# A change to a kernel

A Trainium2 kernel in raw Bass. Each change is traced through the code before it is run; then its result is given, and at the end why.

## The inputs

From the reference program:

~~~python
kernel_name = 'mk_seq_postln_d2_jaxref_r4_7f6b8a'
~~~

The reference program's inputs, by name, type and shape:

~~~text
L0_attn_x: float32 [2, 1024, 512]
L0_attn_wq: float32 [512, 512]
L0_attn_wk: float32 [512, 512]
L0_attn_wv: float32 [512, 512]
L0_attn_wo: float32 [512, 512]
L0_attn_lambda_q1: float32 [16]
L0_attn_lambda_k1: float32 [16]
L0_attn_lambda_q2: float32 [16]
L0_attn_lambda_k2: float32 [16]
L0_attn_subln_w: float32 [32]
L0_ffn_gate_w: int32 [2048, 512]
L0_ffn_gate_scale: float32 [2048]
L0_ffn_up_w: int32 [2048, 512]
L0_ffn_up_scale: float32 [2048]
L0_ffn_down_w: int32 [512, 2048]
L0_ffn_down_scale: float32 [512]
L1_attn_Wq: float32 [512, 512]
L1_attn_Wk: float32 [128, 512]
L1_attn_Wv: float32 [128, 512]
L1_attn_Wo: float32 [512, 512]
L1_attn_lambda_q1: float32 [16]
L1_attn_lambda_k1: float32 [16]
L1_attn_lambda_q2: float32 [16]
L1_attn_lambda_k2: float32 [16]
L1_attn_ln_w: float32 [32]
L1_ffn_weight: float32 [512, 512]
L1_ffn_scale_weight: float32 [512]
L1_ffn_bias: float32 [512]
~~~

## The kernel

This version passes the check below. Parts that the changes do not touch are left out, as marked.

~~~python
import math
from contextlib import ExitStack
import concourse.bass as bass
from concourse import mybir
F32 = mybir.dt.float32
BF16 = mybir.dt.bfloat16
I32 = mybir.dt.int32
F32R = mybir.dt.float32r
ALU = mybir.AluOpType
ACT = mybir.ActivationFunctionType
AX = mybir.AxisListType
ds = bass.ds
P = 128
B, T, D = 2, 1024, 512
TOK = B * T
KD = D // P
CH = 512
NCH = TOK // CH
NT = TOK // P
HD = 16
VD = 2 * HD
NH = D // VD
# ... lines 23 to 28 left out
SROWS = len(Q_PART) * HD
FROWS = SROWS + 2
HALF = P // 2
STACK_LOADS = 2 * (len(Q_PART) + len(K_PART))
KT = T // P
QC = T // CH
QPC = CH // P
HEADS = B * NH
# ... lines 37 to 40 left out
H_SIZE = GROUP_BUFFERS * GT * CH
WRITTEN_OUT = 6
GW = KD * GT * P
# ... lines 44 to 47 left out
PRING = 4
RING = 3
PAIR_RING = 4
SUM_LAG = 2
# ... lines 52 to 56 left out
class Layer:
    def __init__(self, name, k_dims, v_dims, causal, pattern, first_pairs, copied_after):
        self.name, self.k_dims, self.v_dims, self.causal = name, k_dims, v_dims, causal
        self.k_heads = 2 if k_dims == D else 1
        self.q_tiles, self.k_tiles = D // P, k_dims // P
# ... lines 62 to 65 left out
        self.steps = [(qc, kt, max(0, kt - QPC * qc) * P if causal else 0)
                      for qc in range(QC) for kt in range(QPC * (qc + 1) if causal else KT)]
        self.pairs = []
        for qt in range(KT):
            keys = (qt + 1) * P if causal else T
            for kc in range(-(-keys // CH)):
                self.pairs.append((qt, kc, min(CH, keys - kc * CH), causal and kc == qt // QPC))
        self.masking = [u for u, x in enumerate(self.pairs) if x[3]]
        self.qc_last = [max(s for s, x in enumerate(self.steps) if x[0] == qc) for qc in range(QC)]
        self.pattern, self.first_pairs, self.copied_after = pattern, first_pairs, copied_after
        self.items = self.projections() + self.heads()
# ... lines 77 to 88 stand in the diff
        for c in range(NCH):
            work += [("unit", c * MT + m) for m in range(MT)] + [("values", c * QPC + t) for t in range(QPC)]
        out, at, shift_at = [], 0, None
        start = MT + QPC + EARLY_UNITS - 1 + LOAD_SLOTS
        for i, item in enumerate(work):
            out.append(item)
            if shift_at == i:
                out.append(("shift", 0))
            while i >= start and at * (len(work) - start) < self.first_pairs * (i + 1 - start):
                out.append(("pair", *divmod(at, len(self.pairs))))
                at += 1
                if at == len(self.pairs):
                    shift_at = i + 1
# ... lines 102 to 129 stand in the diff
    def masked_before(self, n, u):
        at = self.masking.index(u)
        return (n, self.masking[at - 1]) if at else (n - 1, self.masking[-1])
    def v_column(self, n):
        tile = (n // NH) * KT
        col = (n % NH) * VD if self.v_dims == D else ((n % NH) // (NH // KV_HEADS)) * VD
# ... lines 136 to 144 stand in the diff
        self.offset = -(-nc.sbuf_base // SBUF_ALIGN) * SBUF_ALIGN
        self.whole = ctx.enter_context(nc.sbuf_tensor(name, [P, size], F32))
    def taken_by(self, user, shape, dtype, at=0):
        return self.nc.alloc_sbuf_tensor_at(f"{self.name}_{user}", shape, dtype, offset=self.offset + 4 * at)
class Split:
# ... lines 150 to 153 left out
def product(pe, out, terms, start=True, stop=True):
    passes = [x for lhs, rhs in terms for x in ((lhs.hi, rhs.hi), (lhs.hi, rhs.lo), (lhs.lo, rhs.hi))]
    for i, (lhs, rhs) in enumerate(passes):
        last = pe.matmul(out, lhs, rhs, start=start and i == 0, stop=stop and i == len(passes) - 1)
    return last
def wait_from_first(engine, semaphore, count):
    if not isinstance(count, int) or count > 0:
        engine.wait_ge(semaphore, count)
def attention_phase(nc, L, xT, q_parts_d, k_parts_d, v_sb, attn_area, w_first, neg_lambda, C, early_q, early_k, loads, w_d=None,
                    x_stage=None, xT_d=None):
    S, U, KH, MT = len(L.steps), len(L.pairs), L.k_heads, L.q_tiles + L.k_tiles
    PAIRS = HEADS // 2
    widths = [D, L.k_dims, L.v_dims]
    first_load = xT_d is not None
    attn = attn_area.whole
    with ExitStack() as ctx:
        sb = lambda n, s, d: ctx.enter_context(nc.sbuf_tensor(f"{L.name}_{n}", s, d))
        ps = lambda n, s, d: ctx.enter_context(nc.psum_tensor(f"{L.name}_{n}", s, d))
        sem = lambda n: ctx.enter_context(nc.semaphore(f"{L.name}_{n}"))
        w_at = [KD * sum(widths[:i]) for i in range(3)]
        staged = [attn_area.whole[:, w_first + at:w_first + at + KD * x].rearrange("p (k n) -> p k n", k=KD)
                  for at, x in zip(w_at, widths)]
        w_area = Area(ctx, nc, f"{L.name}_w_hi", max(KD * sum(widths), PRING * 2 * CH + CH + 2 * QPC * VD))
        w = [Split(w_area.taken_by(f"w{n}", [P, KD, x], F32R, at),
                   attn_area.taken_by(f"{L.name}_w{n}_lo", [P, KD, x], F32R, w_first + at))
             for n, at, x in zip("qkv", w_at, widths)]
        part = [[sb(f"part{r}{i}", [P, CH], F32R) for i in range(PARTS)] for r in range(PART_BUFFERS)]
        q = [early_q] + [xT.hi[:, 2 * (i % 2):2 * (i % 2) + 2, (i // 2) * T:(i // 2 + 1) * T] for i in range(PAIR_RING)]
# ... lines 182 to 188 stand in the diff
        shift = sb("shift", [P, 2 * KT], F32)
        shift_rows = [sb(f"shift_rows{i}", [2 * KT, P], F32R) for i in range(2)]
# ... lines 191 to 197 stand in the diff
        p_out = p_work[:, 4, :]
        p_ring = ps("p_ring", [P, RING, CH], F32)
        w_in = x_in = 3 * [None]
        if first_load:
            w_in, x_in = [None, sem("w_in1"), sem("w_in2")], [None] + [sem(f"x_in{c}") for c in range(1, NCH)]
# ... lines 203 to 207 left out
        q_in = [sem(f"q_in{i}") for i in range(PAIR_RING + 1)]
        shift_in = sem("shift_in")
        ready = sem("ready")
        scored, exped, masked, summed, out_copied = (sem("scored"), sem("exped"), sem("masked"), sem("summed"),
                                                     sem("out_copied"))
        filled, freed = sem("filled"), sem("freed")
        shift_made, shift_copied = sem("shift_made"), sem("shift_copied")
        out_recip, out_kept = sem("out_recip"), sem("out_kept")
        loaded = sem("loaded")
        block = ctx.enter_context(nc.Block())
        jobs = [(staged[0][:, i, :], w[0][:, i, :], None) for i in range(KD)]
        if first_load:
            jobs += [(x_stage[:, i, 0:CH], xT[:, i, 0:CH], None) for i in range(KD)]
# ... lines 221 to 223 left out
        def slot(p):
            return 1 + (p - 1) % PAIR_RING if p else 0
        def pair_loaded(p):
            uses = (p - 1) // PAIR_RING + 1 if p else 1
            return 16 * (2 * KH + STACK_LOADS * uses)
        def diagonal(s):
            qc, kt, _ = L.steps[s]
            return L.causal and kt >= QPC * qc
        def selected(n, s):
            return n * sum(diagonal(i) for i in range(S)) + sum(diagonal(i) for i in range(s + 1))
        @block.sync
        def _(sp):
            def load(p):
                i = slot(p)
                if p == 0:
# ... lines 239 to 245 stand in the diff
                for sub in range(2):
                    for at in range(len(Q_PART)):
                        rows = slice(HALF * sub + at * HD, HALF * sub + (at + 1) * HD)
                        kept = slice(Q_PART[at] * HD, (Q_PART[at] + 1) * HD)
                        first = 4 * p + sub
                        sp.dma_start(q[i][rows, :, :].bitcast(F32), q_parts_d[first:first + 3:2, kept, :].rearrange("s r t -> r s t")
                                     ).then_inc(q_in[i], 16)
                        kept = slice(K_PART[at] * HD, (K_PART[at] + 1) * HD)
                        heads = slice(first, first + 3, 2) if KH == 2 else slice(p, p + 1)
                        sp.dma_start(k[i][rows, :, :].bitcast(F32), k_parts_d[heads, kept, :].rearrange("s r t -> r s t")
                                     ).then_inc(q_in[i], 16)
                    if p <= PAIR_RING:
                        for h in range(KH):
                            sp.dma_start(k[i][HALF * sub + SROWS:HALF * sub + FROWS, h, :].bitcast(F32),
                                         ones_rows[:, :].bitcast(F32)).then_inc(q_in[i], 16)
            def shift_row(n):
                sp.wait_ge(shift_copied, 2 * (n + 1))
                for sub in range(2):
                    for i in range(2):
                        row = HALF * sub + SROWS + i
                        sp.dma_start(q[slot(n // 2)][row:row + 1, n % 2, :].bitcast(F32),
                                     shift_rows[i][sub * KT:(sub + 1) * KT, :].bitcast(F32)).then_inc(shift_in, 16)
            def load_w(i):
                sp.dma_start(staged[i], w_d[i].rearrange("(k p) n -> p k n", p=P)).then_inc(w_in[i], 16)
            def load_x(c):
                cols = slice(c * CH, (c + 1) * CH)
                sp.dma_start(x_stage[:, :, cols], xT_d.rearrange("(k p) n -> p k n", p=P)[:, :, cols]
                             ).then_inc(x_in[c], 16)
            def store(u):
                c, m = L.tile[u]
                dst, mm, dims = (q_parts_d, m, D) if m < L.q_tiles else (k_parts_d, m - L.q_tiles, L.k_dims)
                first = (c // QC) * (dims // HD) + mm * (P // HD)
                sp.wait_ge(part_lo, u + 1)
                for i in range(PARTS):
                    sp.dma_start(dst[first:first + P // HD, i * HD:(i + 1) * HD, (c % QC) * CH:(c % QC + 1) * CH],
                                 part[u % PART_BUFFERS][i][:, :].bitcast(F32)).then_inc(stored[u % PART_BUFFERS], 16)
            def wait_stored(units):
                for r in range(PART_BUFFERS):
                    sp.wait_ge(stored[r], 16 * PARTS * len(range(r, units, PART_BUFFERS)))
# ... lines 285 to 289 left out
            for what, *at in L.items:
                if what == "unit":
# ... lines 292 to 296 left out
                elif what == "values" and at[0] in (NT // B - 1, NT // B + QPC - 1):
                    load(1 + at[0] // (NT // B))
                elif what == "score":
# ... lines 300 to 305 left out
            for n in range(1, HEADS):
                shift_row(n)
                if n >= 4 and n % 2 == 0 and n // 2 - 1 + PAIR_RING < PAIRS:
                    load(n // 2 - 1 + PAIR_RING)
            sp.wait_ge(shift_in, 64 * HEADS)
        @block.gpsimd
        def _(pool):
            pool.memset(ones_rows[:, :].bitcast(F32), 1.0).then_inc(ready, 1)
            if L.causal:
                pool.memset(mask[:, :], 0.0).then_inc(mask_made, 1)
                pool.wait_ge(mask_made, 1)
                pool.affine_select(out=mask[:, CH - P:CH], in_=mask[:, CH - P:CH], compare_op=ALU.is_ge, fill=MASKED,
                                   base=0, pattern=[[-1, P]], channel_multiplier=1).then_inc(mask_made, 1)
            if first_load:
                for c in range(1, NCH):
                    pool.wait_ge(x_in[c], 16)
                    for i in range(KD):
                        at = (slice(None), i, slice(c * CH, (c + 1) * CH))
# ... lines 324 to 326 left out
            for n in range(HEADS):
                for s in range(S):
                    if diagonal(s):
                        off = L.steps[s][2]
                        part = prob[(n * S + s) % PRING][:, :, off:off + P]
                        pool.wait_ge(exped, n * S + s + 1)
                        pool.affine_select(out=part, in_=part, compare_op=ALU.is_ge, fill=0.0, base=0,
                                           pattern=[[0, 2], [1, P]], channel_multiplier=-1).then_inc(masked, 1)
                if n == 1:
                    pool.wait_ge(summed, 2 * S)
                    for dst, src in loads:
                        pool.dma_start(dst, src).then_inc(loaded, 16)
# ... lines 339 to 382 stand in the diff
                first, final = kt == 0, s == L.qc_last[qc]
                if step == 0:
                    pe.wait_ge(v_kept, NT)
                if first and n + qc:
                    pe.wait_ge(out_copied, QC * n + qc)
                if diagonal(s):
                    pe.wait_ge(masked, selected(n, s))
                else:
                    pe.wait_ge(exped, step + 1)
                tile, col = L.v_column(n)
                v = v_sb[:, (tile + kt) * L.v_dims + col:(tile + kt) * L.v_dims + col + VD]
                for sub in range(2):
                    for i, lhs in enumerate((v, ones[:, :])):
                        r0 = (2 * sub + i) * VD
                        summing = pe.matmul(p_out[r0:r0 + VD, off:CH], lhs, prob[step % PRING][:, sub, off:CH],
                                            start=first, stop=final)
# ... lines 399 to 405 stand in the diff
                turning.then_inc(filled, 1)
            def unit(u):
                c, m = L.tile[u]
                if u == 0:
                    pe.wait_ge(split_lo, qk_jobs)
                if first_load and c and m == 0:
                    pe.wait_ge(pool_lo, KD * c)
                if u == L.q_tiles:
# ... lines 414 to 417 left out
                product(pe, p_qk[:, u % QK_BANKS, :],
                        [(lhs[:, i, mm * P:(mm + 1) * P], xT[:, i, c * CH:(c + 1) * CH]) for i in range(KD)]
# ... lines 420 to 427 left out
            pe.wait_ge(ready, 3)
            for what, *at in L.items:
                if what == "unit":
                    unit(*at)
                elif what == "values":
# ... lines 433 to 438 stand in the diff
                    sum_up(*at)
                elif what == "turn":
                    turn(*at)
                else:
                    turn_shift(*at)
        @block.scalar
        def _(act):
            def copy_out(n, qc):
                act.wait_ge(summed, n * S + L.qc_last[qc] + 1)
                if n + qc:
                    before = ("turn", n, qc - 1) if qc else ("turn", n - 1, QC - 1)
                    act.wait_ge(filled, L.filled_at[before])
                act.activation(sums[:, :], p_out[:, :], ACT.Copy).then_inc(out_copied, 1)
# ... lines 452 to 458 stand in the diff
                               scale=HD ** -0.5).then_inc(exped, 1)
            for i, (src, to, came) in enumerate(jobs):
                if came:
                    act.wait_ge(came, 16)
                act.activation(to.hi, src, ACT.Copy).then_inc(split_hi, 1)
            for what, *at in L.items:
                if what == "unit":
# ... lines 466 to 469 left out
                    act.activation(part[u % PART_BUFFERS][0][:, :], p_qk[:, u % QK_BANKS, :], ACT.Copy
                                   ).then_inc(part_hi, 1)
                elif what == "values":
                    t = at[0]
                    act.wait_ge(v_done, t + 1)
                    act.activation(v_sb[:, t * L.v_dims:(t + 1) * L.v_dims], p_v[:, t % V_BANKS, 0:L.v_dims], ACT.Copy
                                   ).then_inc(v_kept, 1)
            copies = {}
            for n in range(HEADS):
                for qc, s in enumerate(L.qc_last):
                    copies.setdefault(min(n * S + s + L.copied_after[qc], HEADS * S - 1), []).append((n, qc))
            for step in range(HEADS * S):
                exp(*divmod(step, S))
                for at in copies.get(step, []):
# ... lines 484 to 510 stand in the diff
            def copy_shift(n):
                turned = p_ring[0:2 * KT, L.bank_at["shift", n] % RING, 0:P]
                dve.wait_ge(filled, L.filled_at["shift", n])
                if n:
                    dve.wait_ge(shift_in, 64 * n)
# ... lines 516 to 519 left out
                dve.wait_ge(shift_copied, 2 * (n + 1))
                dve.sem_inc(freed, 1)
            def keep(n, qc):
                kept, bank = QC * n + qc, L.bank_at["turn", n, qc]
                dve.wait_ge(filled, L.filled_at["turn", n, qc])
# ... lines 525 to 542 stand in the diff
            dve.wait_ge(ready, 3)
            for i, (src, to, _) in enumerate(jobs):
                dve.wait_ge(split_hi, i + 1)
                dve.tensor_tensor(to.lo, src, to.hi, ALU.subtract).then_inc(split_lo, 1)
            for what, *at in L.items:
                if what == "unit":
                    u = at[0]
                    dve.wait_ge(part_hi, u + 1)
                    dve.tensor_tensor(part[u % PART_BUFFERS][1][:, :], p_qk[:, u % QK_BANKS, :],
                                      part[u % PART_BUFFERS][0][:, :], ALU.subtract).then_inc(part_lo, 1)
# ... lines 553 to 558 stand in the diff
                elif what == "turn":
                    keep(*at)
def tile_pipeline(engine, *stages, written_out=WRITTEN_OUT):
    def step(i, par, live=lambda t: True):
        for lag, f in stages:
            if live(i - lag):
                f(i - lag, (par - lag) % 2)
    for i in range(written_out):
        step(i, i % 2, lambda t: t >= 0)
    if written_out < NT:
        with engine.Fori(0, (NT - written_out) // 2, 1) as j:
            for par in range(2):
                step(2 * j + (written_out + par), par)
    for i in range(NT, NT + max(lag for lag, _ in stages)):
        step(i, i % 2, lambda t: t < NT)
def mix_phase(nc, name, attn, wo_area, norm_w, x, xT, C, loads, convert=None):
    with ExitStack() as ctx:
        sb = lambda n, s, d: ctx.enter_context(nc.sbuf_tensor(f"{name}_{n}", s, d))
        ps = lambda n, s, d: ctx.enter_context(nc.psum_tensor(f"{name}_{n}", s, d))
        sem = lambda n: ctx.enter_context(nc.semaphore(f"{name}_{n}"))
        wo_stage = wo_area.whole[:, :].rearrange("p (k n) -> p k n", k=KD)
        wo = Split(sb("wo_hi", [P, KD, D], F32R), wo_area.taken_by(f"{name}_wo_lo", [P, KD, D], F32R))
        square = sb("square", [P, D], F32)
# ... lines 582 to 584 left out
        normed = [sb(f"normed{i}", [P, D], F32) for i in range(2)]
# ... lines 586 to 592 left out
        p_o = ps("p_o", [P, 2, D], F32)
# ... lines 594 to 602 left out
        block = ctx.enter_context(nc.Block())
# ... lines 604 to 612 left out
        def _(dve):
            def invert(t, par):
                dve.wait_ge(rooted, t + 1)
                wait_from_first(dve, scaled, t)
                dve.reciprocal(inv_rms[:, :], rms[:, :]).then_inc(inverted, 1)
                dve.wait_ge(inverted, t + 1)
                wait_from_first(dve, turned, t - 1)
                dve.tensor_tensor(normed[par][:, :].rearrange("p (h w) -> p h w", w=VD),
                                  attn[:, ds(t * D, D)].rearrange("p (h w) -> p h w", w=VD),
                                  inv_rms[:, :].unsqueeze(2).to_broadcast([P, NH, VD]), ALU.mult).then_inc(scaled, 1)
            def scalars(t, par):
                dve.wait_ge(std_done, t + 1)
                wait_from_first(dve, y_done, t)
                dve.reciprocal(rstd[:, :], std[:, :]).then_inc(rstd_done, 1)
                dve.wait_ge(rstd_done, t + 1)
                dve.scalar_tensor_tensor(out=offset[:, :], in0=mv[:, 0:1], scalar=-1.0, in1=rstd[:, :],
                                         op0=ALU.mult, op1=ALU.mult).then_inc(offset_done, 1)
# ... lines 630 to 638 left out
            def mean_squares(t, par):
                dve.wait_ge(squared, t + 1)
                wait_from_first(dve, rooted, t)
                dve.tensor_reduce(mean_sq[:, :], square[:, :].rearrange("p (h w) -> p h w", w=VD), AX.X,
# ... lines 643 to 653 left out
            for k in range(KD):
                dve.tensor_scalar(wo_stage[:, k, :], wo_stage[:, k, :], norm_w, 1.0 - LAMBDA_INIT, ALU.mult,
                                  ALU.mult).then_inc(wo_scaled, 1)
# ... lines 657 to 662 left out
        def _(act):
# ... lines 664 to 668 left out
            def deviation(t, par):
                act.wait_ge(stat2, t + 1)
                wait_from_first(act, rstd_done, t)
                act.activation(std[:, :], mv[:, 1:2], ACT.Sqrt, bias=C.eps[:, 0:1]).then_inc(std_done, 1)
            def turned_value(t, par):
                act.wait_ge(turned, t + 1)
                wait_from_first(act, projected, t - 1)
                act.activation(normed_T[par].hi[:, :, :], p_nT[:, par, :, :], ACT.Copy).then_inc(turned_hi, 1)
            def squares(t, par):
                wait_from_first(act, summed, t)
                act.activation(square[:, :], attn[:, ds(t * D, D)], ACT.Square).then_inc(squared, 1)
# ... lines 680 to 683 left out
            def y_value(t, par):
                act.wait_ge(y_turned, t + 1)
                act.activation(xT.hi[:, :, ds(t * P, P)], p_yT[:, par, :, :], ACT.Copy).then_inc(y_hi, 1)
            for k in range(KD):
                act.wait_ge(wo_scaled, k + 1)
                act.activation(wo.hi[:, k, :], wo_stage[:, k, :], ACT.Copy).then_inc(wo_hi, 1)
# ... lines 690 to 692 left out
        def _(pe):
            def turn(t, par):
                pe.wait_ge(scaled, t + 1)
                wait_from_first(pe, turned_lo, t - 1)
                for i in range(KD):
                    last = pe.transpose(p_nT[:, par, i, :], normed[par][:, i * P:(i + 1) * P], C.ident[:, :])
                last.then_inc(turned, 1)
# ... lines 700 to 704 left out
            def turn_y(t, par):
                pe.wait_ge(y_done, t + 1)
                wait_from_first(pe, y_lo, t - 1)
                for i in range(KD):
                    last = pe.transpose(p_yT[:, par, i, :], x[:, t, i * P:(i + 1) * P], C.ident[:, :])
                last.then_inc(y_turned, 1)
            pe.wait_ge(wo_lo, KD)
            tile_pipeline(pe, (3, project), (5, turn_y), (1, turn), written_out=NT)
def convert_weights(pool, area, done=None):
    for i in range(3):
        piece = area.whole[:, i * GW:(i + 1) * GW]
        converted = pool.tensor_scalar(piece, piece.bitcast(I32), 1.0, -ZERO_POINT, ALU.mult, ALU.add)
        if done is not None:
            converted.then_inc(done, 1)
# ... lines 719 to 723 left out
def ffn_phase(nc, weights, areas, d_scale, room, scales, x, xT, C, loads):
    name = "ffn"
    with ExitStack() as ctx:
        sb = lambda n, s, d: ctx.enter_context(nc.sbuf_tensor(f"{name}_{n}", s, d))
        ps = lambda n, s, d: ctx.enter_context(nc.psum_tensor(f"{name}_{n}", s, d))
        sem = lambda n: ctx.enter_context(nc.semaphore(f"{name}_{n}"))
# ... lines 730 to 764 left out
        def _(sp):
            def load(g, par):
                wait_from_first(sp, d_done, (g - 1) * (NCH * QPC))
                for dst, src in ffn_group_loads(stage[par], weights, g):
                    sp.dma_start(dst, src).then_inc(w_in, 16)
            for dst, src in loads:
                sp.dma_start(dst, src).then_inc(loaded, 16)
# ... lines 772 to 775 left out
            sp.wait_ge(loaded, 16 * len(loads))
            sp.wait_ge(w_in, 16 * 3 * (GROUPS - 1))
# ... lines 778 to 783 left out
        def _(pe):
# ... lines 785 to 801 left out
            def turn(c):
                for t in range(QPC):
# ... lines 804 to 806 left out
                    for i in range(KD):
                        last = pe.transpose(p_yT[:, t % 2, i, :], x[:, u, i * P:(i + 1) * P], C.ident[:, :])
                    last.then_inc(y_turned, 1)
# ... lines 810 to 824 left out
        def _(act):
            def gate_up(g, c, par):
                n = g * NCH + c
                for i in range(GT):
# ... lines 829 to 837 left out
                    act.activation(h.hi[:, c % 2, i, :], h_full[i % 2][:, :], ACT.Copy).then_inc(h_hi, 1)
            def prepare(g, par, i):
# ... lines 840 to 844 left out
                act.activation(w[par].hi[:, piece], real[par][:, piece], ACT.Copy).then_inc(w_hi, 1)
            def deviation(c):
                act.wait_ge(stat2, (c + 1) * QPC)
                wait_from_first(act, rstd_done, c)
                act.activation(std[:, :], mv[:, :, 1], ACT.Sqrt, bias=C.eps[:, 0:1]).then_inc(std_done, 1)
# ... lines 850 to 854 left out
            def y_value(c):
                for t in range(QPC):
                    u = c * QPC + t
                    act.wait_ge(y_turned, u + 1)
                    act.activation(xT.hi[:, :, u * P:(u + 1) * P], p_yT[:, t % 2, :, :], ACT.Copy).then_inc(y_hi, 1)
# ... lines 860 to 878 left out
        def _(dve):
            def gate_up(g, c, par):
                n = g * NCH + c
                for i in range(GT):
# ... lines 883 to 888 left out
                    dve.scalar_tensor_tensor(out=h_full[i % 2][:, :], in0=p_u[:, i % 2, :],
                                             scalar=group_scales[par][:, 1, i:i + 1], in1=silu[i % 2][:, :],
                                             op0=ALU.mult,
                                             op1=ALU.mult).then_inc(h_done, 1)
# ... lines 893 to 895 left out
            def add(n, c, final=False):
# ... lines 897 to 910 left out
                if final:
                    dve.wait_ge(std_done, c + 1)
                    wait_from_first(dve, y_done, c * QPC)
                    dve.reciprocal(rstd[:, :], std[:, :]).then_inc(rstd_done, 1)
                    dve.wait_ge(rstd_done, c + 1)
                    dve.scalar_tensor_tensor(out=offset[:, :], in0=mv[:, :, 0], scalar=-1.0, in1=rstd[:, :],
                                             op0=ALU.mult, op1=ALU.mult).then_inc(offset_done, 1)
# ... lines 918 to 924 left out
            def prepare(g, par, i):
# ... lines 926 to 929 left out
                if i == 2:
                    wait_from_first(dve, w_real, 3 * g)
                    for k in range(GT):
                        cols = slice(2 * GW + k * D, 2 * GW + (k + 1) * D)
# ... lines 934 to 939 left out
            def group(g, par):
                last = isinstance(g, int) and g > 0
# ... lines 942 to 957 left out
def linear_phase(nc, w_area, scale, bias, x, xT, out_d, C):
    name = "lin"
    BANKS = 4
    with ExitStack() as ctx:
        sb = lambda n, s, d: ctx.enter_context(nc.sbuf_tensor(f"{name}_{n}", s, d))
        ps = lambda n, s, d: ctx.enter_context(nc.psum_tensor(f"{name}_{n}", s, d))
        sem = lambda n: ctx.enter_context(nc.semaphore(f"{name}_{n}"))
# ... lines 965 to 979 left out
        def _(sp):
            for t in range(NT):
                sp.wait_ge(y_done, t + 1)
                sp.dma_start(out_d[t * P:(t + 1) * P, :], x[:, t, :]).then_inc(stored, 16)
            sp.wait_ge(stored, 16 * NT)
# ... lines 985 to 997 left out
        def _(act):
            def deviation(t, par):
                act.wait_ge(stat2, t + 1)
                wait_from_first(act, rstd_done, t)
                act.activation(std[:, :], mv[:, 1:2], ACT.Sqrt, bias=C.eps[:, 0:1]).then_inc(std_done, 1)
# ... lines 1003 to 1006 left out
            for k in range(KD):
                act.wait_ge(w_scaled, k + 1)
                act.activation(w.hi[:, k, :], w_stage[:, k, :], ACT.Copy).then_inc(w_hi, 1)
            tile_pipeline(act, (1, deviation), (1, normalise))
        @block.vector
        def _(dve):
# ... lines 1013 to 1023 left out
            def scalars(t, par):
                dve.wait_ge(std_done, t + 1)
                wait_from_first(dve, y_done, t)
                dve.reciprocal(rstd[:, :], std[:, :]).then_inc(rstd_done, 1)
                dve.wait_ge(rstd_done, t + 1)
                dve.scalar_tensor_tensor(out=offset[:, :], in0=mv[:, 0:1], scalar=-1.0, in1=rstd[:, :],
                                         op0=ALU.mult, op1=ALU.mult).then_inc(offset_done, 1)
            for k in range(KD):
                dve.tensor_tensor(w_stage[:, k, :], w_stage[:, k, :], scale, ALU.mult).then_inc(w_scaled, 1)
# ... lines 1033 to 1038 left out
def setup_phase(nc, C, lambdas, neg_lambda, norm_ws, norm_w, loads):
    with ExitStack() as ctx:
        sb = lambda n, s, d: ctx.enter_context(nc.sbuf_tensor(f"set_{n}", s, d))
        sem = lambda n: ctx.enter_context(nc.semaphore(f"set_{n}"))
# ... lines 1043 to 1050 left out
        def _(sp):
            for dst, src in loads:
                sp.dma_start(dst, src).then_inc(rest_in, 16)
            for l in range(2):
# ... lines 1055 to 1058 left out
                for i in range(P // VD):
                    sp.dma_start(norm_w[i * VD:(i + 1) * VD, l:l + 1], norm_ws[l].unsqueeze(1)).then_inc(rest_in, 16)
            sp.wait_ge(rest_in, 16 * (len(loads) + 2 * (P // VD)))
        @block.gpsimd
        def _(pool):
            pool.memset(C.ident[:, :], 0.0).then_inc(blank, 1)
            pool.memset(C.eps[:, :], EPS).then_inc(blank, 1)
# ... lines 1066 to 1069 left out
        def _(dve):
            dve.wait_ge(v_in, 16 * 8)
            dve.tensor_tensor(prod[:, :, :, :], vec[:, :, :, 0, :], vec[:, :, :, 1, :], ALU.mult).then_inc(products, 1)
            dve.wait_ge(products, 1)
            dve.tensor_reduce(dots[:, :, :], prod[:, :, :, :], AX.X, ALU.add).then_inc(products, 1)
# ... lines 1075 to 1082 left out
def program(nc, A, out):
# ... lines 1084 to 1088 left out
    with ExitStack() as ctx:
        sb = lambda n, s, d: ctx.enter_context(nc.sbuf_tensor(n, s, d))
        C = Constants()
        C.ident = sb("ident", [P, P], F32)
        C.eps = sb("eps", [P, 1], F32)
        neg_lambda = [sb(f"neg_lambda{l}", [P, 1], F32) for l in range(2)]
# ... lines 1095 to 1174 left out
~~~

## The check

Each version is built for the chip and then run in the instruction-level simulator with its race detector on. The run must end, and the outputs must be finite and agree with the reference within bounds. A version can fail by a data race, a semaphore race, a deadlock, NaN or inf, wrong values, a read of memory that it has not written, or a refusal by the build. The simulator fills memory that was never written with NaN and refuses most reads of bytes that still belong to an earlier tile.

## Change 1, to the kernel above

~~~diff
--- before.py
+++ after.py
@@ -77,12 +77,17 @@
         later = [x[1] for x in self.items[self.items.index(("shift", 0)):] if x[0] == "unit"]
         self.shift_store = later[1] if len(later) > 1 else None
         self.filled_at, self.bank_at = {}, {}
-        bank = 0
+        bank = fills = 0
         for item in self.items:
-            if item[0] in ("pair", "shift", "turn"):
-                self.bank_at[item] = bank
-                self.filled_at[item] = len(self.bank_at)
-                bank += 2 if item[0] == "pair" else 1
+            if item[0] == "pair":
+                self.bank_at["maxima", *item[1:], 0], self.bank_at["maxima", *item[1:], 1] = bank, bank + 1
+                fills += 1
+                self.filled_at["maxima", *item[1:], 0] = self.filled_at["maxima", *item[1:], 1] = fills
+                bank += 2
+            elif item[0] in ("maxima", "shift", "turn"):
+                fills += 1
+                self.bank_at[item], self.filled_at[item] = bank, fills
+                bank += 1
     def projections(self):
         MT = self.q_tiles + self.k_tiles
         work = []
@@ -102,28 +107,30 @@
         return out
     def heads(self):
         S, U = len(self.steps), len(self.pairs)
-        out, scores, sums, pairs, shifts = [], 0, 0, self.first_pairs, 1
-        turns = []
-        while scores < SUM_LAG:
-            out.append(("score", *divmod(scores, S)))
-            scores += 1
+        done = {"score": [SUM_LAG] * 2, "maxima": [self.first_pairs] * 2, "sum": 0, "shift": 1}
+        out, turns = [("score", *divmod(i, S), sub) for i in range(SUM_LAG) for sub in range(2)], []
+        def take(name, size, sub):
+            at = done[name][sub]
+            done[name][sub] += 1
+            if at < HEADS * size:
+                out.append((name, *divmod(at, size), sub))
         for _ in range(HEADS):
             for what in self.pattern:
-                if what == "S" and scores < HEADS * S:
-                    out.append(("score", *divmod(scores, S)))
-                    scores += 1
-                elif what == "P" and pairs < HEADS * U:
-                    out.append(("pair", *divmod(pairs, U)))
-                    pairs += 1
-                elif what == "X" and shifts < HEADS:
-                    out.append(("shift", shifts))
-                    shifts += 1
+                if what in "SUV":
+                    for sub in {"S": (0, 1), "U": (0,), "V": (1,)}[what]:
+                        take("score", S, sub)
+                elif what in "PQR":
+                    for sub in {"P": (0, 1), "Q": (0,), "R": (1,)}[what]:
+                        take("maxima", U, sub)
+                elif what == "X" and done["shift"] < HEADS:
+                    out.append(("shift", done["shift"]))
+                    done["shift"] += 1
                 elif what == "T" and turns:
                     out.append(("turn", *turns.pop(0)))
                 elif what == "W":
-                    n, s = divmod(sums, S)
+                    n, s = divmod(done["sum"], S)
                     out.append(("sum", n, s))
-                    sums += 1
+                    done["sum"] += 1
                     if s in self.qc_last:
                         turns.append((n, self.qc_last.index(s)))
         return out + [("turn", *t) for t in turns]
@@ -136,9 +143,10 @@
         return tile, col
     def k_head(self, n):
         return n % 2 if self.k_heads == 2 else 0
-L0 = Layer("l0", D, D, False, "STWSPWSPWSPWPSWPSSWPSWPWSPSWPWPSXWSPWPSSTWPWPWPSWSP",
+L0 = Layer("l0", D, D, False, "SQWPSRWRSQQVWRSUPWTRSQWWPSSQWTWURSQRWXVUQVWUVPQWWPUVQVWQRWSURPWWRURV",
            24, (2, 1))
-L1 = Layer("l1", D // 4, D // 4, True, "SPWWPSSWPSTWSPSWWPSXSPWPWPWPSSWPPSWWPST", 20, (2, 1))
+L1 = Layer("l1", D // 4, D // 4, True, "VUPWSQRSTWQRWWSPSWQQSQSQWXTWRSVQRWRSPUWRQWRSURRWWQV",
+           20, (1, 1))
 class Area:
     def __init__(self, ctx, nc, name, size):
         self.nc, self.name = nc, name
@@ -182,7 +190,7 @@
         k = [early_k] + [xT.lo[:, 2 * (i % 2):2 * (i % 2) + KH, (i // 2) * T:(i // 2 + 1) * T] for i in range(PAIR_RING)]
         prob = [w_area.taken_by(f"prob{i}", [P, 2, CH], F32, i * 2 * CH) for i in range(PRING)]
         sums = w_area.taken_by("sums", [P, CH], F32, PRING * 2 * CH)
-        half = w_area.taken_by("half", [P, 2, QPC, VD], F32, PRING * 2 * CH + CH)
+        half = w_area.taken_by("half", [P, QPC, 2, VD], F32, PRING * 2 * CH + CH)
         ones_rows = attn_area.taken_by(f"{L.name}_ones_rows", [2, T], F32R, NT * D - T)
         ones = sb("ones", [P, VD], F32)
         maxima = sb("maxima", [P, 2, 2 * KT, 2], F32)
@@ -191,7 +199,7 @@
         if L.causal:
             masked_scores = [sb(f"masked_scores{i}", [P, CH], BF16) for i in range(2)]
             mask, mask_made = sb("mask", [P, CH], F32), sem("mask_made")
-        recip = sb("recip", [P, QPC, 2], F32)
+        recip = sb("recip", [P, QPC, 2, 1], F32)
         p_work = ps("p_work", [P, QK_BANKS + V_BANKS, CH], F32)
         p_qk, p_v = p_work[:, 0:QK_BANKS, :], p_work[:, QK_BANKS:QK_BANKS + V_BANKS, :]
         p_score = p_work[:, 0:4, :].rearrange("p (i s) c -> p i s c", s=2)
@@ -239,7 +247,7 @@
                     wait_stored(MT + 2)
                     sp.wait_ge(ready, 3)
                 elif p > PAIR_RING:
-                    sp.wait_ge(scored, (p - PAIR_RING + 1) * 2 * S)
+                    sp.wait_ge(scored, (p - PAIR_RING + 1) * 4 * S)
                 else:
                     wait_stored(QC * MT)
                     sp.wait_ge(v_done, NT // B * ((i - 1) // 2 + 1))
@@ -339,44 +347,40 @@
             pool.wait_ge(loaded, 16 * len(loads))
         @block.tensor
         def _(pe):
-            def take_banks(item, count):
-                last = L.bank_at[item] + count - 1
-                if last >= RING:
-                    pe.wait_ge(freed, last - RING + 1)
-            def pair(n, u):
+            def take_bank(item):
+                if L.bank_at[item] >= RING:
+                    pe.wait_ge(freed, L.bank_at[item] - RING + 1)
+            def pair(n, u, subs=(0, 1)):
                 qt, kc, keys, _ = L.pairs[u]
                 i = slot(n // 2)
                 if u == 0:
                     pe.wait_ge(q_in[i], pair_loaded(n // 2))
-                take_banks(("pair", n, u), 2)
-                for sub in range(2):
+                for sub in subs:
+                    take_bank(("maxima", n, u, max(subs)))
                     rows = slice(HALF * sub, HALF * sub + SROWS)
-                    filling = pe.matmul(p_ring[:, (L.bank_at["pair", n, u] + sub) % RING, 0:keys],
+                    filling = pe.matmul(p_ring[:, L.bank_at["maxima", n, u, sub] % RING, 0:keys],
                                         q[i][rows, n % 2, qt * P:(qt + 1) * P],
                                         k[i][rows, L.k_head(n), kc * CH:kc * CH + keys], start=True, stop=True)
                 filling.then_inc(filled, 1)
             def turn_shift(n):
                 pe.wait_ge(shift_made, n + 1)
-                take_banks(("shift", n), 1)
+                take_bank(("shift", n))
                 pe.matmul(p_ring[0:2 * KT, L.bank_at["shift", n] % RING, 0:P], shift[:, :], C.ident[:, :], start=True,
                           stop=True).then_inc(filled, 1)
-            def score(n, s):
+            def score(n, s, sub):
                 qc, kt, off = L.steps[s]
                 i, step = slot(n // 2), n * S + s
                 if step == 0:
                     pe.wait_ge(part_lo, L.units)
                 elif step == 1:
                     pe.wait_ge(v_kept, NT - 1)
-                if s == 0:
+                if s == 0 and sub == 0:
                     pe.wait_ge(shift_in, 64 * (n + 1))
                 if step >= 2:
                     pe.wait_ge(exped, step - 1)
-                for sub in range(2):
-                    rows = slice(HALF * sub, HALF * sub + FROWS)
-                    scoring = pe.matmul(p_score[:, step % 2, sub, off:CH],
-                                        k[i][rows, L.k_head(n), kt * P:(kt + 1) * P],
-                                        q[i][rows, n % 2, qc * CH + off:(qc + 1) * CH], start=True, stop=True)
-                scoring.then_inc(scored, 1)
+                rows = slice(HALF * sub, HALF * sub + FROWS)
+                pe.matmul(p_score[:, step % 2, sub, off:CH], k[i][rows, L.k_head(n), kt * P:(kt + 1) * P],
+                          q[i][rows, n % 2, qc * CH + off:(qc + 1) * CH], start=True, stop=True).then_inc(scored, 1)
             def sum_up(n, s):
                 qc, kt, off = L.steps[s]
                 step = n * S + s
@@ -399,7 +403,7 @@
                 summing.then_inc(summed, 1)
             def turn(n, qc):
                 pe.wait_ge(out_copied, QC * n + qc + 1)
-                take_banks(("turn", n, qc), 1)
+                take_bank(("turn", n, qc))
                 for i in range(QPC):
                     turning = pe.transpose(p_ring[:, L.bank_at["turn", n, qc] % RING, i * P:(i + 1) * P],
                                            sums[:, i * P:(i + 1) * P], C.ident[:, :])
@@ -433,6 +437,8 @@
                     values(*at)
                 elif what == "pair":
                     pair(*at)
+                elif what == "maxima":
+                    pair(*at[:2], at[2:])
                 elif what == "score":
                     score(*at)
                 elif what == "sum":
@@ -452,7 +458,7 @@
             def exp(n, s):
                 qc, kt, off = L.steps[s]
                 step = n * S + s
-                act.wait_ge(scored, step + 1)
+                act.wait_ge(scored, 2 * (step + 1))
                 if step >= PRING:
                     act.wait_ge(summed, step - PRING + 1)
                 act.activation(prob[step % PRING][:, :, off:CH], p_score[:, step % 2, :, off:CH], ACT.Exp,
@@ -484,27 +490,26 @@
                     copy_out(*at)
         @block.vector
         def _(dve):
-            def reduce(n, u):
+            def reduce(n, u, subs=(0, 1)):
                 qt, kc, keys, masking = L.pairs[u]
-                bank = L.bank_at["pair", n, u]
                 if u == 0 and n >= 2:
                     dve.wait_ge(shift_made, n - 1)
-                dve.wait_ge(filled, L.filled_at["pair", n, u])
-                for sub in range(2):
+                for sub in subs:
+                    dve.wait_ge(filled, L.filled_at["maxima", n, u, sub])
                     to = maxima[:, n % 2, sub * KT + qt, kc:kc + 1]
-                    scores = p_ring[:, (bank + sub) % RING, 0:keys]
+                    scores = p_ring[:, L.bank_at["maxima", n, u, sub] % RING, 0:keys]
                     if masking:
                         if (n, u, sub) == (0, L.masking[0], 0):
                             dve.wait_ge(mask_made, 2)
                         before = (n, u) > (0, L.masking[0]) and L.masked_before(n, u)
                         if before:
-                            dve.wait_ge(freed, L.bank_at["pair", before[0], before[1]] + sub + 1)
+                            dve.wait_ge(freed, L.bank_at["maxima", before[0], before[1], sub] + 1)
                         dve.tensor_tensor_reduce(masked_scores[sub][:, 0:keys], scores, mask[:, CH - keys:CH], 1.0, MASKED,
                                                  ALU.add, ALU.max, to).then_inc(freed, 1)
                     else:
                         dve.tensor_reduce(to, scores, AX.X, ALU.max).then_inc(freed, 1)
             def make_shift(n):
-                dve.wait_ge(freed, L.bank_at["pair", n, U - 1] + 2)
+                dve.wait_ge(freed, max(L.bank_at["maxima", n, U - 1, sub] for sub in range(2)) + 1)
                 if n:
                     dve.wait_ge(filled, L.filled_at["shift", n - 1])
                 dve.tensor_reduce(shift[:, :], maxima[:, n % 2, :, :], AX.X, ALU.max, negate=True).then_inc(shift_made, 1)
@@ -525,18 +530,16 @@
                 cols = p_ring[:, bank % RING, :].rearrange("p (b s w) -> p b s w", b=QPC, s=2)
                 if kept:
                     dve.wait_ge(out_kept, kept)
-                dve.reciprocal(recip[:, :, :], cols[:, :, :, VD]).then_inc(out_recip, 1)
+                dve.reciprocal(recip[:, :, :, 0], cols[:, :, :, VD]).then_inc(out_recip, 1)
                 dve.wait_ge(out_recip, kept + 1)
-                dve.tensor_tensor(half[:, 0, :, :], cols[:, :, 0, 0:VD], recip[:, :, 0:1].to_broadcast([P, QPC, VD]),
-                                  ALU.mult)
-                dve.tensor_tensor(half[:, 1, :, :], cols[:, :, 1, 0:VD], recip[:, :, 1:2].to_broadcast([P, QPC, VD]),
+                dve.tensor_tensor(half[:, :, :, :], cols[:, :, :, 0:VD], recip[:, :, :, :].to_broadcast([P, QPC, 2, VD]),
                                   ALU.mult).then_inc(freed, 1)
                 dve.wait_ge(freed, bank + 1)
                 tiles = attn[:, :].rearrange("p (t c) -> p t c", c=D)
                 tile = (n // NH) * KT + qc * QPC
                 to = tiles[:, tile:tile + QPC, (n % NH) * VD:(n % NH + 1) * VD]
                 dve.scalar_tensor_tensor(
-                    out=to, in0=half[:, 1, :, :], scalar=neg_lambda, in1=half[:, 0, :, :],
+                    out=to, in0=half[:, :, 1, :], scalar=neg_lambda, in1=half[:, :, 0, :],
                     op0=ALU.mult, op1=ALU.add).then_inc(out_kept, 1)
             dve.memset(ones[:, :], 1.0).then_inc(ready, 1)
             dve.memset(maxima[:, :, :, :], -3e38).then_inc(ready, 1)
@@ -553,6 +556,10 @@
                 elif what == "pair":
                     reduce(*at)
                     if at[1] == U - 1:
+                        make_shift(at[0])
+                elif what == "maxima":
+                    reduce(*at[:2], at[2:])
+                    if at[1] == U - 1 and L.bank_at[what, *at] > L.bank_at[what, *at[:2], 1 - at[2]]:
                         make_shift(at[0])
                 elif what == "shift":
                     copy_shift(*at)
~~~

### Trace

1. The hunks in order.
 - `Layer.__init__`: `pair` items now fill `bank_at`/`filled_at` under `("maxima", n, u, sub)`. Single `maxima` items take one bank and one fill.
 - `heads`: scores and maxima are issued per sub, with separate counters `done[name][sub]`.
 - `L0`, `L1`: new patterns using S/U/V and P/Q/R. L1 also gets `copied_after` (1, 1).
 - `half` becomes `[P, QPC, 2, VD]` and `recip` becomes `[P, QPC, 2, 1]`.
 - `load`: the wait on `scored` doubles.
 - PE: `take_bank`, `pair(..., subs)`, and `score(n, s, sub)`, which increments `scored` once per sub.
 - PE dispatch gains `maxima`.
 - ACT: `exp` waits for `2 * (step + 1)`.
 - DVE: `reduce` per sub, `make_shift`, `keep` in one multiply, and dispatch for `maxima`.

2. Shapes. T=1024, CH=512, KT=8, QC=2. L0 has S=16 steps and U=16 pairs. L1 is causal: S=4+8=12 and U=4+8=12.

3. Do the patterns carry the right totals? L0 in tens: `SQWPSRWRSQ QVWRSUPWTR SQWWPSSQWT WURSQRWXVU QVWUVPQWWP UVQVWQRWSU RPWWRURV`. S occurs 9 times, U 7, V 7, so each sub gets 16 scores. P 6, Q 10, R 10 give 16 maxima per sub. W 16, T 2, X 1. The totals close for L0.

4. Ring numbering. Is `filled_at` equal to the increment that each fill makes? A `pair` item increments `filled` once after two matmuls, and both subs record that one `fills`. A `maxima` item increments once with its own count. `freed` is incremented once per bank: each `reduce` sub, `copy_shift` by `sem_inc`, `keep` by its multiply. DVE and PE walk the same `L.items`. For a two-bank pair, `take_bank(("maxima", n, u, max(subs)))` waits for the higher bank both times, which covers the lower. This closes.

5. Could `make_shift` run before both subs of the last pair? The dispatch asks `at[1] == U - 1 and L.bank_at[what, *at] > L.bank_at[what, *at[:2], 1 - at[2]]`, so only the later-issued sub fires it. Each sub's counter is monotone, so its earlier pairs are already done. At `X` (position 38) of the first pattern trip, maxima per sub stand at 24+9=33, past the 32 that complete head 1, so shift 1 has its `shift_made`. Closed.

6. `keep`. `cols` is `[P, 4, 2, 64]` over one 512-word bank; `cols[:, :, :, 0:VD]`, `half` and the broadcast `recip` are all `[P, 4, 2, 32]`. One tensor input is in PSUM and one in SBUF, which the Trainium skill permits on VectorE. `half` keeps its size. `dve.wait_ge(freed, bank + 1)` precedes the final read of it. The final instruction takes sub 1 times `neg_lambda` plus sub 0, as before. Closed.

7. `scored`. The producer is `pe.matmul(p_score[:, step % 2, sub, off:CH], ...).then_inc(scored, 1)`. The consumer is `act.wait_ge(scored, 2 * (step + 1))`, then a read of `p_score[:, step % 2, :, off:CH]`, both subs. Does count 2(step+1) always mean that both subs of `step` have been issued? It is one shared counter, so that depends on the order in the pattern.

8. L0, first head, as (sub 0 done, sub 1 done), starting at (2, 2) with count 4. Position 1 S: (3, 3). Position 5 S: (4, 4). Position 9 S: (5, 5), count 10. Position 12 V: (5, 6), which is sub 1 of step 5, count 11. Position 15 S emits sub 0 of step 5, count 12, then sub 1 of step 6, count 13. `exp(5)` needs 12, and both its halves are there. Position 16 U: (7, 7), count 14, completing step 6. A leading V followed by S is therefore safe, because S emits the lagging sub 0 first.

9. Further on: position 21 S (8, 8), 26 S (9, 9), 27 S (10, 10), count 20. Position 32 U emits sub 0 of step 10: (11, 10), count 21. Position 34 S iterates `(0, 1)`, so it emits sub 0 of step 11 first: (12, 10), count 22. Only then does it emit sub 1 of step 10: (12, 11), count 23. Position 39 V emits sub 1 of step 11, count 24.
 `exp(10)` waits for 2·11 = 22. That count is met by sub 0 of step 11, while sub 1 of step 10 is still to come. ACT reads `p_score[:, 0, 1, :]` while PE writes it.

10. Does another wait order the two? ACT's other wait in `exp(10)` is `summed >= 10 - 4 + 1 = 7`; by position 34 PE has issued eight sums, all before this score. The PE write of sub 1, step 10 waits `exped >= 9`, which frees the bank from step 8 but does not involve `exp(10)`. Sub 0 of step 11 waits `exped >= 10`, that is `exp(9)`, which needs count 20 and has it. So nothing halts, and nothing places the matmul before the read. MATMULs complete in program order per the Trainium skill's TensorE page, so increment 22 precedes completion of the matmul that gives 23. The read is released too early on every schedule.

11. The memory is one PSUM bank: `p_score` is `p_work[:, 0:4, :]` split as `(i s)`, with i=0, s=1, i.e. bank 1 of `p_work`. An ACT read against a TensorE write in the same bank and quadrants is what the Trainium skill's PSUM page calls a collision, and the hardware does not arbitrate it. `exp(10)` would otherwise take step 8's scores for sub 1.

12. Remaining places. In L0 the later orders are U V, U V, U V, then V S U, and U V at the end: (18, 18), so each head trip begins balanced and the fault recurs once per head while scores remain. L1 `VUPWSQRSTWQRWWSPSWQQSQSQWXTWRSVQRWRSPUWRQWRSURRWWQV`: V U, then S runs, V S S U (sub 1 leading), S, U V. Sub 0 leads only between that final U and V with no S between, so L1 is sound.
 The `load` wait at `4 * S` per pair falls on complete heads: around the head boundary sub 1 leads (15, 16), then S emits sub 0 of step 15 and gives (16, 16), count 32 exactly.

13. Weighing. Ring numbering, `make_shift` and `keep` close. The one fault found is the single `scored` count in L0 at `U R S`: `exp(10)` of head 0 is released at 22 by the wrong matmul. It is certain from the issue order, no deadlock precedes it, and the bytes had been written earlier by step 8, so an unwritten read does not come first. The forecast is a data race on the score bank between TensorE's write and the ScalarE read.

Verdict before the run: it fails with a data race (chance of passing: 4 in 100).

### Result

The version failed with a data race.

~~~text
PsumBankConflict: PSUM bank conflict (core 0): Activation READ(l0_p_work) and the earlier PE WRITE(l0_p_work) both use PSUM bank 1, partitions 0-31, and nothing orders them: the earlier instruction is PE instruction #696 and engine Activation is only synchronized with PE instructions through #695.
Prior Instruction I-1529 :  PE Matmult wait:S[l0_exped]>=9 out=[dt.float32@l0_p_work_set+512:[[2560, 128], [1, 512]]] in=[dt.float32r@x_early_q_111_set+262656:[[4096, 50], [1, 512]], dt.float32r@x_early_k_112_set+262400:[[4096, 50], [1, 128]]] start_tensor_calc=True stop_tensor_calc=True tile_size=(64, 128) tile_position=(64, 0)  update:S[l0_scored]++1
Current Instruction I-8784 : ACT Activation wait:S[l0_summed]>=7 out=[dt.float32@l0_w_hi_prob2_121_set:[[1024, 128], [1, 1024]]] in=[dt.float32@l0_p_work_set:[[2560, 128], [1, 1024]], 0, 0.25, 0] func=ActivationFunctionType.Exp  update:S[l0_exped]++1
~~~

## Trying a fix

Steps 9 to 11 already found this fault. `Activation READ(l0_p_work)` is `exp(10)`, whose own wait is `summed >= 7`; the unordered write, with `exped >= 9` and `tile_position=(64, 0)`, is sub 1 of step 10, in bank 1. The `scored` wait must count both subs' actual places in `L.items`.

~~~diff
--- before.py
+++ after.py
@@ -78,5 +78,6 @@
         self.shift_store = later[1] if len(later) > 1 else None
         self.filled_at, self.bank_at = {}, {}
-        bank = fills = 0
+        self.scored_at = {}
+        bank = fills = scores = 0
         for item in self.items:
             if item[0] == "pair":
@@ -89,4 +90,7 @@
                 self.bank_at[item], self.filled_at[item] = bank, fills
                 bank += 1
+            elif item[0] == "score":
+                scores += 1
+                self.scored_at[item[1:3]] = scores
     def projections(self):
         MT = self.q_tiles + self.k_tiles
@@ -144,5 +148,5 @@
     def k_head(self, n):
         return n % 2 if self.k_heads == 2 else 0
-L0 = Layer("l0", D, D, False, "SQWPSRWRSQQVWRSUPWTRSQWWPSSQWTWURSQRWXVUQVWUVPQWWPUVQVWQRWSURPWWRURV",
+L0 = Layer("l0", D, D, False, "SQWPSRWRSQQVWRSUPWTRSQWWPSSQWWTURSQRWXVUQVWUVPQWWPUVQVWQRWSURPWWRURV",
            24, (2, 1))
 L1 = Layer("l1", D // 4, D // 4, True, "VUPWSQRSTWQRWWSPSWQQSQSQWXTWRSVQRWRSPUWRQWRSURRWWQV",
@@ -375,5 +379,5 @@
                 elif step == 1:
                     pe.wait_ge(v_kept, NT - 1)
-                if s == 0 and sub == 0:
+                if s == 0:
                     pe.wait_ge(shift_in, 64 * (n + 1))
                 if step >= 2:
@@ -459,5 +463,5 @@
                 qc, kt, off = L.steps[s]
                 step = n * S + s
-                act.wait_ge(scored, 2 * (step + 1))
+                act.wait_ge(scored, L.scored_at[n, s])
                 if step >= PRING:
                     act.wait_ge(summed, step - PRING + 1)
~~~

`scored_at` makes `exp(10)` wait for 23. Two faults behind it are mended too: at position 59 sub 1 of the next head came first and skipped `shift_in`, and `turn(0, 0)` came after `sum(1, 0)`, though `copy_out(0, 1)` between them waits for it; T now follows the eighth W. Each wait then names work issued earlier. Bank numbers follow the items. The remaining risk lies in the left-out lines and further hidden faults. Chance of passing: 84 in 100.

The patched version passed the check.

The pass confirms the five hunks together; none ran alone, and the patched version was not run on a chip. `scored_at` cures the reported race. The printed lines show the missed `shift_in` wait and the late `turn(0, 0)`, but no run showed either. The halves keep the change's separate places; only T moves, one item later. `load` still trusts `4 * S`, which holds because each printed head boundary falls exactly on that count; a wait taken from `scored_at` would not depend on that.

## Why change 1 failed

A count wait does not cover an instruction that the engine issues after the increments it counts; this follows from the code and the message. Before the change one increment followed both halves of a score, so the count could not stop between them.

The second rule covers `shift_in`: a wait guarded by one half does not cover the other when that one is issued first. The old `score` waited before both halves.

The third rule covers T: on one in-order engine, an item must stand before the work that waits for its effect. With the eighth W at position 31 and T at 19 and 30, `turn(0, 0)` falls in the next trip, behind `sum(1, 0)`. That sum needs `out_copied` at 2, which `copy_out(0, 1)` gives only after `turn(0, 0)`: a deadlock by the printed lines. The old L0 pattern had a T at position 41, after its eighth W.

A chip could be harmed: the PSUM page of the Trainium skill has a ScalarE read and a TensorE write in one bank and quadrant collide without arbitration if they meet, and a read ahead of the write takes step 8's scores for sub 1.

The trace in hindsight. Steps 8 to 11 decided it, and their counts recompute: 20, 21, 22, 23, eight sums issued, bank 1. Step 12 is false where it gives L1 as "V S S U"; the string has V S U, and its conclusion that the `scored` count is sound in L1 still holds.

Step 12 also stopped short at the L0 head boundary: that `S` next emits sub 1 of step 16, and `if s == 0 and sub == 0` skips its `shift_in` wait, so the matmul can read shift rows still in flight. Step 3 counted the letters of L0 but not whether each T comes after the W it serves, which leaves the deadlock over `turn(0, 0)`. Both would be met after the reported race, and no run showed either. The patched version mends both. No verdict step rested on left-out lines.

To carry over. When work counted by one semaphore is split into halves that a schedule can emit out of order, list the emission order and check that each count names the intended halves, and that a guard tied to one half covers the other. Check too that each item of a new schedule stands before the work that waits for it, since right totals do not show it.
